# A change to a kernel

A Trainium2 kernel in Tile for eight cores. Each change is traced through the code before it is run; then its result is given, and at the end why.

## The inputs

From the reference program:

~~~python
kernel_name = 'mk_macaron_d1_jaxref_r8_beb9ea'
_drawn_inputs = setup_float32
def setup_float32(seed: int=0):
    np.random.seed(seed)
    _w = jnp.asarray
    def _L0_attn_setup():
        import jax, jax.numpy as jnp
        import numpy as np
        D_MODEL = 128
        N_HEAD = 16
        HEAD_DIM = D_MODEL // N_HEAD
        EPS = 1e-06
        B, T = (4, 128)
        def _eml(x, agg, eps=EPS):
            return jnp.log(jnp.abs(x) + eps) - jnp.log(agg + eps)
        def _split_heads(t):
            b, s, _ = t.shape
            return t.reshape(b, s, N_HEAD, HEAD_DIM).transpose(0, 2, 1, 3)
        key = jax.random.key(0)
        k0, k1, k2, k3 = jax.random.split(key, 4)
        x = jax.random.normal(k0, (B, T, D_MODEL), dtype=jnp.float32)
        bound = 0.1 / np.sqrt(D_MODEL)
        w_qkv = jax.random.uniform(k1, (3 * D_MODEL, D_MODEL), jnp.float32, -bound, bound)
        w_ky = jax.random.uniform(k2, (D_MODEL, D_MODEL), jnp.float32, -bound, bound)
        w_proj = jax.random.uniform(k3, (D_MODEL, D_MODEL), jnp.float32, -bound, bound)
        return {'x': x, 'w_qkv': w_qkv, 'w_ky': w_ky, 'w_proj': w_proj}
    _L0_attn_in = _L0_attn_setup()
    def _L0_ffn_setup():
        import jax, jax.numpy as jnp
        import numpy as np
        S, N, D, F, E = (256, 8, 128, 512, 8)
        STD = 0.02
        key = jax.random.key(0)
        ks = jax.random.split(key, 5)
        x = jax.random.normal(ks[0], (S, N, D), dtype=jnp.float32)
        Wg = jax.random.normal(ks[1], (E, D), dtype=jnp.float32) * STD
        W1 = jax.random.normal(ks[2], (E, F, D), dtype=jnp.float32) * STD
        b1 = jnp.zeros((E, F), dtype=jnp.float32)
        W2 = jax.random.normal(ks[3], (E, D, F), dtype=jnp.float32) * STD
        b2 = jnp.zeros((E, D), dtype=jnp.float32)
        return {'x': x, 'Wg': Wg, 'W1': W1, 'b1': b1, 'W2': W2, 'b2': b2}
    _L0_ffn_in = _L0_ffn_setup()
    _d = {'L0_attn_x': _L0_attn_in['x'], 'L0_attn_w_qkv': _L0_attn_in['w_qkv'], 'L0_attn_w_ky': _L0_attn_in['w_ky'], 'L0_attn_w_proj': _L0_attn_in['w_proj'], 'L0_ffn_Wg': _L0_ffn_in['Wg'], 'L0_ffn_W1': _L0_ffn_in['W1'], 'L0_ffn_b1': _L0_ffn_in['b1'], 'L0_ffn_W2': _L0_ffn_in['W2'], 'L0_ffn_b2': _L0_ffn_in['b2']}
    _x0 = _d['L0_attn_x']
    _d['L0_attn_x'] = jax.random.normal(jax.random.fold_in(jax.random.key(0), 1), (4, 512, 128), dtype=_x0.dtype)
    del _x0
    return _d
def setup_float32(seed=0):
    import zlib
    import numpy as np
    out = dict(_drawn_inputs(seed))
    spreads = {'L0_ffn_b1': (0.0, 0.8), 'L0_ffn_b2': (0.0, 0.457)}
    factors = {'L0_attn_w_qkv': 8.0,
     'L0_attn_w_ky': 8.0,
     'L0_attn_w_proj': 8.0,
     'L0_ffn_Wg': 2.965,
     'L0_ffn_W1': 5.925,
     'L0_ffn_W2': 5.367}
    for name, (base, spread) in spreads.items():
        noise = np.random.default_rng([zlib.crc32(name.encode()), seed]).standard_normal(out[name].shape)
        drawn = base * np.exp(spread * noise) if base else spread * noise
        out[name] = jnp.asarray(drawn.astype(out[name].dtype))
    for name, factor in factors.items():
        out[name] = (out[name] * factor).astype(out[name].dtype)
    return out
def setup_inputs():
    return {k: jnp.asarray(v).astype(jnp.bfloat16) for k, v in setup_float32(0).items()}
~~~

## The kernel

This version passes the check below. Parts that the changes do not touch are left out, as marked.

~~~python
import math
from concourse import mybir, bass
from concourse.libnrt import get_dma_mask_from_physical, logical_to_physical_core_id, PhysicalAddress
AF = mybir.ActivationFunctionType
ALU = mybir.AluOpType
AX = mybir.AxisListType
PSUM = bass.MemoryType.PSUM
BF = mybir.dt.bfloat16
F16 = mybir.dt.float16
F32 = mybir.dt.float32
I32 = mybir.dt.int32
# ... lines 12 to 19 stand in the diff
        "L0_attn_w_ky": ("hbm", None),
        "L0_ffn_W1": (("core_a", "core_b", "hbm"), None, None),
        "L0_ffn_W2": (("core_a", "core_b", "hbm"), None, None),
    }
def phys(arm, r):
    lg = arm.logical - arm.logical % 8 + r
    return logical_to_physical_core_id(lg % 128, arm.node_id_4, trn_type="TRN2")
def peer(arm, r):
    ph = phys(arm, r)
    pa = PhysicalAddress.from_phys(ph)
    return dict(pid=pa.pnc, routing_id=arm.pa.rid, dma_engine_mask=get_dma_mask_from_physical(arm.pa.phys, ph))
def incs(arm, srcs):
    return sum(bin(get_dma_mask_from_physical(phys(arm, s), arm.pa.phys)).count("1") for s in srcs)
ORDER = """
PQ0 Q0 PY0 PK.0 KYa KYb LY.000 K.0 PY1 EX.000 LY.001 KY1 V EX.001 LY.002 VA LY.011 CLIP.000 EX.002 CUM CLIP.001 MASK.000 EX.011
# ... lines 35 to 40 left out
ABS.110 LN.102 PV.100 ABS.111 LN.110 PV.102 NA LN.111 PV.110 PV.111 NB
# ... lines 42 to 45 left out
def kernel(tc, ins, outs):
    nc = tc.nc
    with tc.sbuf_pool(name="cst", bufs=1) as cst, tc.sbuf_pool(name="wk", bufs=2) as wk, \
            tc.sbuf_pool(name="eb", bufs=6) as eb, tc.sbuf_pool(name="gb", bufs=4) as gbp, \
            tc.tile_pool(name="ps", bufs=3, space=PSUM) as pp, tc.tile_pool(name="ps1", bufs=1, space=PSUM) as pp1, \
            tc.manual_schedule(engines={ET.PE, ET.Activation, ET.DVE, ET.Pool, ET.SP}):
        body(tc, nc, ins, outs, cst, wk, eb, gbp, pp, pp1)
def body(tc, nc, ins, outs, cst, wk, eb, gbp, pp, pp1):
    x = ins["L0_attn_x"]
    out = outs[0]
    ve, ac, te, gp = nc.vector, nc.scalar, nc.tensor, nc.gpsimd
    def big():
        return pp.tile([128, 2, 512], F32, name="big")
    def bank(n):
        return pp1.tile([128, 512], F32, name=n)
    W1 = cst.tile([128, 8, 512], BF, name="W1")
    W2 = cst.tile([128, 8, 512], BF, name="W2")
    xall = cst.tile([128, 2, 256], BF, name="xall")
    oall = cst.tile([128, 2, 2, 64], BF, name="oall")
    every = cst.tile([128, 8, 256], BF, name="every")
    w1n = cst.tile([128, 4, 128], BF, name="w1n")
    nc.sync.dma_start(out=w1n[:], in_=ins["L0_ffn_W1"][0].rearrange("(f c) d -> f c d", c=4))
    xb = cst.tile([128, 2, 128], BF, name="xb")
    nc.scalar.dma_start(out=xb[:], in_=x[0].rearrange("(p t) d -> p t d", t=2))
    ac.preload_act_table_set("natural_log_exp_and_others")
    wgn = cst.tile([8, 128], BF, name="wgn")
    nc.sync.dma_start(out=wgn[:], in_=ins["L0_ffn_Wg"][:, :])
# ... lines 73 to 79 stand in the diff
    dif = cst.tile([128, 128], F32, name="dif")
    gp.iota(dif[:], pattern=[[1, 128]], base=0, channel_multiplier=-1, allow_small_or_imprecise_dtypes=True)
    ones = cst.tile([128, 256], BF, name="ones")
    ve.memset(ones[:], 1.0)
# ... lines 84 to 95 stand in the diff
    def bank(n):
        return pp1.tile([128, 512], F32, name=n)
    ve.memset(b1z[:], 0.0)
    for i in range(2):
        nc.sync.dma_start(out=b1z[32 * i:32 * i + 8, :], in_=ins["L0_ffn_b1"][:, :])
    indf = cst.tile([128, 8], F32, name="indf")
    for i in range(4):
        gp.iota(indf[32 * i:32 * i + 32], pattern=[[1, 8]], base=0, channel_multiplier=-1, allow_small_or_imprecise_dtypes=True)
    iota8 = cst.tile([128, 8], F32, name="iota8")
    gp.iota(iota8[:], pattern=[[1, 8]], base=0, channel_multiplier=0, allow_small_or_imprecise_dtypes=True)
    iof = cst.tile([128, 8 * C2], F32, name="iof")
    gp.iota(iof[:], pattern=[[1, 8 * C2]], base=0, channel_multiplier=0, allow_small_or_imprecise_dtypes=True)
# ... lines 108 to 122 stand in the diff
    ve.tensor_scalar(out=identf[:], in0=dif[:], scalar1=0.0, scalar2=None, op0=ALU.is_equal)
    stri = cst.tile([128, 128], BF, name="stri")
    ve.tensor_scalar(out=stri[:], in0=dif[:], scalar1=0.0, scalar2=None, op0=ALU.is_gt)
    ind = cst.tile([128, 8, C2], BF, name="ind")
    ve.tensor_scalar(out=ind[:], in0=indf[:].unsqueeze(2).to_broadcast([128, 8, C2]), scalar1=0.0, scalar2=None, op0=ALU.is_equal)
    base = {}
    for c in (C1, C2):
        base[c] = cst.tile([128, 2, 8], BF, name="base%d" % c)
        ve.tensor_scalar(out=base[c][:], in0=iota8[:].unsqueeze(1).to_broadcast([128, 2, 8]), scalar1=c / 128.0, scalar2=None, op0=ALU.mult)
    io16 = cst.tile([128, 8 * C2], F16, name="io16")
    id16 = cst.tile([128, 128], F16, name="id16")
    utri = cst.tile([128, 128], BF, name="utri")
    cmf = cst.tile([128, 128], F32, name="cmf")
    cmc = cst.tile([128, 128], I32, name="cmc")
    cmi = cst.tile([128, 512], I32, name="cmi")
    cm2 = cst.tile([128, 384], I32, name="cm2")
    def transposes(v, srcs, idn=ident, w=128):
        for i, s in enumerate(srcs):
            te.transpose(out=v[0:s.shape[1], i * w:i * w + s.shape[0]], in_=s, identity=idn[0:s.shape[0], 0:s.shape[0]])
    def warm(o, n, rhs):
        for _ in range(n):
            te.matmul(o, lhsT=ident[:], rhs=rhs, start=True, stop=True, skip_group_check=True)
    def bigbf():
        return big()[:].rearrange("p a b -> p (a b)").bitcast(BF)
    def ln_stats(src):
        mv = wk.tile([128, 2, 2], F32, name="mv")
        st = wk.tile([128, 2, 6], F32, name="st")
        for t in range(2):
            ve.bn_stats(out=st[:, t, :], in_=src[:, t, :])
        for t in range(2):
            ve.bn_aggr(out=mv[:, t, :], in_=st[:, t, :])
        rs = wk.tile([128, 2], F32, name="rs")
        ac.activation(out=rs[:], in_=mv[:, :, 1], func=AF.Ln, bias=epsc[:])
        ac.activation(out=rs[:], in_=rs[:], func=AF.Exp, scale=-0.5)
        return mv, rs
    nc.sync.dma_start(out=wpn[:], in_=ins["L0_attn_w_proj"][:, :])
    def fill(n, h=None):
        o = bank("b")[:, 0:128] if h is None else h[:, 0, 384:512]
        for _ in range(n):
            te.matmul(o, lhsT=ident[:], rhs=ones[:, 0:128], start=h is None, stop=True, skip_group_check=True)
    fill(15)
    v, va1 = bigbf(), bigbf()
    transposes(v, [w1n[:, c, :] for c in range(2)])
    transposes(va1, [w1n[:, c, :] for c in range(2, 4)])
    xT0 = cst.tile([128, 256], F32, name="xT0")
    v2 = bigbf()
    transposes(v2, [xb[:, t, :] for t in range(2)])
# ... lines 170 to 174 left out
    ve.tensor_scalar(out=wgf[:], in0=wgn[:], scalar1=-1.0 / 128, scalar2=0.0, op0=ALU.mult, op1=ALU.add, accum_out=wgm[:])
    ac.activation(out=w1t[:, 0:256], in_=v[:, 0:256], func=AF.Copy)
    ve.tensor_copy(out=w1t[:, 256:512], in_=va1[:, 0:256])
    inc1 = cc.remote_dma_broadcast_einops(W1[:], w1t[:], remote_sem=cc.sems[0], repeat="R p f -> S p R f")
    ve.tensor_scalar(out=wgf[:], in0=wgn[:], scalar1=wgm[:], scalar2=None, op0=ALU.add)
    ac.activation(out=xT0[:], in_=v2[:, 0:256], func=AF.Copy)
    gp.memset(cmi[:], 0x7fffffff)
    gp.memset(cm2[:], 0x7fffffff)
    zer = cst.tile([128, 128], BF, name="zer")
    gp.memset(zer[:], 0.0)
    wpad = cst.tile([128, 3, 8, 32], BF, name="wpad")
    va = cst.tile([128, 4, 8, 9], BF, name="va")
    fill(6)
    wgp = bank("a")
    te.transpose(out=wgp[:, 0:8], in_=wgf[:], identity=identf[0:8, 0:8])
    fill(4)
    st0 = wk.tile([128, 2, 6], F32, name="st")
    ve.bn_stats(out=st0[:, 0, :], in_=xb[:, 0, :])
    ve.tensor_copy(out=wgt[:], in_=wgp[:, 0:8])
    ve.bn_stats(out=st0[:, 1, :], in_=xb[:, 1, :])
    mv0 = wk.tile([128, 2, 2], F32, name="mv")
    for t in range(2):
        ve.bn_aggr(out=mv0[:, t, :], in_=st0[:, t, :])
    ve.tensor_scalar(out=utri[:], in0=dif[:], scalar1=0.0, scalar2=None, op0=ALU.is_ge)
    ve.tensor_scalar(out=id16[:], in0=dif[:], scalar1=0.0, scalar2=None, op0=ALU.is_equal)
    ve.tensor_scalar(out=cmf[:], in0=utri[:], scalar1=-1.0, scalar2=None, op0=ALU.mult)
    ve.tensor_copy(out=io16[:], in_=iof[:])
    wgs = cst.tile([128, 2, 8], BF, name="wgs")
    ve.tensor_copy(out=wgs[:, 0, :], in_=wgt[:])
    ve.tensor_copy(out=cmc[:], in_=cmf[:])
    rs0 = wk.tile([128, 2], F32, name="rs")
    ac.activation(out=rs0[:], in_=mv0[:, :, 1], func=AF.Ln, bias=epsc[:])
    ac.activation(out=rs0[:], in_=rs0[:], func=AF.Exp, scale=-0.5)
    stats1 = (mv0, rs0)
    if True:
        def w2_transposes():
            v = bigbf()
            transposes(v, [w2n[:].rearrange("d (f c) -> d c f", c=4)[:, c, :] for c in range(4)])
            ac.activation(out=w2t[:], in_=v[:, 0:512], func=AF.Copy)
        def w2_broadcast():
            return cc.remote_dma_broadcast_einops(W2[:], w2t[:], remote_sem=cc.sems[1], repeat="R p f -> S p R f")
        def bias1(h, j, C):
            for c in range(4):
                for i in range(2):
                    r = slice(32 * i, 32 * i + 32)
                    te.matmul(h[:, i, c * C:(c + 1) * C], lhsT=b1z[r, :].rearrange("p (f c) -> p c f", c=4)[:, c, :], rhs=ind[r, 2 * j + i, 0:C],
                              start=(c == 0), stop=False, skip_group_check=True)
        def pre_bias(C):
            hs = [big(), big()]
            for j in range(2):
                bias1(hs[j], j, C)
            return hs
        def logits(xTt, C):
            lg, rk = bank("a"), bank("b")
            for t in range(2):
                te.matmul(lg[:, t * 8:t * 8 + 8], lhsT=xTt(t), rhs=wgt[:], start=(t == 0), stop=True, skip_group_check=True)
            te.matmul(rk[:, 0:16], lhsT=ones[:, 0:128], rhs=base[C][:].rearrange("p a b -> p (a b)"), start=True, stop=False, skip_group_check=True)
            return lg, rk
        def moe(src, xTt, dst, first, stats, hs, lr=None, make_src=None):
            C = C1 if first else C2
            NS = 8 * C
            H = NS // 2
            incw2 = None
            if first:
                lr = logits(xTt, C)
# ... lines 240 to 242 left out
            if not first:
                lz = wk.tile([128, 16], F32, name="lz")
                ac.activation(out=lz[:], in_=lg[:, 0:16], func=AF.Copy)
            mx = wk.tile([128, 2, 8], F32, name="mx")
            ix = wk.tile([128, 2, 8], U32, name="ix")
            oh = wk.tile([128, 2, 8], BF, name="oh")
            xn = wk.tile([128, 2, 128], BF, name="xn")
            def norm(t, eng):
                eng.tensor_scalar(out=xn[:, t, :], in0=src[:, t, :], scalar1=mv[:, t, 0:1], scalar2=rs[:, t:t + 1], op0=ALU.subtract, op1=ALU.mult)
            if first:
                mv, rs = stats
                hs = [big()]
                bias1(hs[0], 0, C)
                fill(6, hs[0])
            else:
                fill(7, hs[0])
            for t in range(2):
                ve.max(out=mx[:, t, :], in_=lg[:, t * 8:t * 8 + 8])
            for t in range(2):
                ve.max_index(out=ix[:, t, :], in_max=mx[:, t, :], in_values=lg[:, t * 8:t * 8 + 8])
            ve.tensor_tensor(out=oh[:], in0=iota8[:].unsqueeze(1).to_broadcast([128, 2, 8]), in1=ix[:, :, 0:1].to_broadcast([128, 2, 8]), op=ALU.is_equal)
            z = wk.tile([128, 2, 8], F32, name="zl")
            sl = wk.tile([128, 2], F32, name="sl")
# ... lines 266 to 268 left out
            def zops(eng):
                if not first:
                    for t in range(2):
                        gp.tensor_scalar(out=z[:, t, :], in0=lz[:, t * 8:t * 8 + 8], scalar1=mx[:, t, 0:1], scalar2=rs[:, t:t + 1], op0=ALU.subtract, op1=ALU.mult)
                    zf = z[:].rearrange("p a b -> p (a b)")
                    gp.tensor_tensor(out=zf, in0=etile[:], in1=zf, op=ALU.pow)
                    return
                for t in range(2):
                    eng.tensor_scalar(out=z[:, t, :], in0=lz[:, t * 8:t * 8 + 8], scalar1=mx[:, t, 0:1], scalar2=rs[:, t:t + 1], op0=ALU.subtract, op1=ALU.mult)
                ac.activation(out=z[:], in_=z[:], func=AF.Exp)
                ac.preload_act_table_set("gelu_and_others")
            def slots():
                for t in range(2):
                    ve.scalar_tensor_tensor(out=jk[:, t, :], in0=rk[:, t * 8:t * 8 + 8], scalar=1.0, in1=oh[:, t, :], op0=ALU.mult, op1=ALU.mult, accum_out=sl[:, t:t + 1])
            def place(i):
                for t in range(2):
                    ve.tensor_scalar(out=P[:, t, i * H:(i + 1) * H], in0=io16[:, i * H:(i + 1) * H], scalar1=sl[:, t:t + 1], scalar2=None, op0=ALU.is_equal)
            if first:
                norm(0, gp)
# ... lines 288 to 294 stand in the diff
                pid = nc.sync.partition_id()
# ... lines 296 to 302 stand in the diff
                make_src()
            te.matmul(rk[:, 0:8], lhsT=stri[:], rhs=oh[:, 0, :], start=False, stop=False, skip_group_check=True)
            te.matmul(rk[:, 8:16], lhsT=ones[:, 0:128], rhs=oh[:, 0, :], start=False, stop=False, skip_group_check=True)
            te.matmul(rk[:, 8:16], lhsT=stri[:], rhs=oh[:, 1, :], start=False, stop=False, skip_group_check=True)
            for t in range(2):
                te.matmul(rk[:, 16:24], lhsT=ones[:, 0:128], rhs=oh[:, t, :], start=False, stop=True, skip_group_check=True)
            if first:
                hs.append(big())
                bias1(hs[1], 1, C)
                fill(7, hs[0])
            else:
                fill(11, hs[0])
# ... lines 315 to 330 stand in the diff
                mv = wk.tile([128, 2, 2], F32, name="mv")
                st = wk.tile([128, 2, 6], F32, name="st")
                for t in range(2):
                    ve.bn_stats(out=st[:, t, :], in_=src[:, t, :])
# ... lines 335 to 351 stand in the diff
            X = lambda i: xdp[0] if i == 0 else xdp[1][:, 0, :]
            for i in range(2):
                for t in range(2):
                    te.matmul(X(i)[:, 0:H], lhsT=xn[:, t, :], rhs=P[:, t, i * H:(i + 1) * H], start=(t == 0), stop=(t == 1))
            xd = wk.tile([128, 2, H], BF, name="xd")
            for i in range(2):
                for q in range(2):
                    o, w = xd[:, i, q * 2 * C:(q + 1) * 2 * C], X(i)[:, q * 2 * C:(q + 1) * 2 * C]
                    if i == 0 or not first:
                        ve.tensor_copy(out=o, in_=w)
                    else:
                        ac.activation(out=o, in_=w, func=AF.Copy)
            xdf = xd[:].rearrange("p a b -> p (a b)")
            if first:
                gp.memset(wpad[:].rearrange("p a b c -> p (a b c)"), 0.0)
                gp.memset(va[:].rearrange("p a b c -> p (a b c)"), 1.0)
                cc.wait_inc(cc.sems[0], inc1, acquire=[W1[:]])
                cc.wait_inc(cc.sems[1], incw2, acquire=[W2[:]])
            gs = []
            def mat1(j):
                if j >= 2:
                    hs.append(big())
                    bias1(hs[j], j, C)
                for i in range(2):
                    e = 2 * j + i
                    for c in range(4):
                        te.matmul(hs[j][:, i, c * C:(c + 1) * C], lhsT=W1[:, e, c * 128:(c + 1) * 128], rhs=xdf[:, e * C:(e + 1) * C],
                                  start=False, stop=(c == 3), skip_group_check=True)
                g = gbp.tile([128, 2, 4 * C], BF, name="g")
                if j == 3:
                    for i in range(2):
                        ac.activation(out=g[:, i, :], in_=hs[j][:, i, 0:4 * C], func=AF.Gelu)
# ... lines 384 to 417 stand in the diff
            ve.reciprocal(out=pr[:], in_=pr[:])
            mat1(1)
            mat1(2)
            mat1(3)
            rv = nc.values_load(ci[0:1, 0:1], engines=(ET.PE, ET.Activation, ET.DVE), min_val=0, max_val=256)
            def copy(on_ve, o, i):
                if on_ve:
# ... lines 425 to 455 stand in the diff
                ohf = wk.tile([128, 2, 8], F32, name="ohf")
                ve.tensor_copy(out=ohf[:], in_=oh[:])
                vo = bigbf()
                transposes(vo, [oh[:, t, :] for t in range(2)])
                ohT = wk.tile([8, 256], BF, name="ohT")
                ve.tensor_copy(out=ohT[:], in_=vo[0:8, 0:256])
                vx = bigbf()
                xm = wk.tile([128, 2, 8, 128], BF, name="xm")
                for t in range(2):
                    for e in range(8):
                        ve.tensor_scalar(out=xm[:, t, e, :], in0=xn[:, t, :], scalar1=ohf[:, t, e:e + 1], scalar2=None, op0=ALU.mult)
                transposes(vx, [xm[:, t, e, :] for e in range(8) for t in range(2)])
                xmT = wk.tile([128, 8, 256], BF, name="xmT")
                ve.tensor_copy(out=xmT[:].rearrange("p a b -> p (a b)"), in_=vx[:, 0:2048])
                h = big()
                for c in range(4):
                    o = h[:, c // 2, (c % 2) * 256:(c % 2) * 256 + 256]
                    te.matmul(o, lhsT=b1z[0:8, :].rearrange("p (f c) -> p c f", c=4)[:, c, :], rhs=ohT[:], start=(c % 2 == 0), stop=False, skip_group_check=True)
                    for e in range(8):
                        te.matmul(o, lhsT=W1[:, e, c * 128:(c + 1) * 128], rhs=xmT[:, e, :], start=False, stop=(e == 7), skip_group_check=True)
                g = gbp.tile([128, 4, 256], BF, name="gd", bufs=1)
                ac.activation(out=g[:].rearrange("p a b -> p (a b)"), in_=h[:].rearrange("p a b -> p (a b)"), func=AF.Gelu)
                if first:
                    ac.preload_act_table_set("natural_log_exp_and_others")
                bs = bank("a")
                acc = wk.tile([128, 2, 128], F32, name="acc")
                for t in range(2):
                    te.matmul(bs[:, t * 128:(t + 1) * 128], lhsT=ohT[:, t * 128:(t + 1) * 128], rhs=b2z[:], start=(t == 0), stop=True, skip_group_check=True)
                ve.tensor_copy(out=acc[:].rearrange("p a b -> p (a b)"), in_=bs[:, 0:256])
                for t in range(2):
                    y = big()
                    for c in range(4):
                        for k in range(2):
                            te.matmul(y[:, k, :], lhsT=g[:, c, t * 128:(t + 1) * 128], rhs=W2[:, 4 * k:4 * k + 4, c * 128:(c + 1) * 128],
                                      start=(c == 0), stop=(c == 3))
                    for e in range(8):
                        ve.scalar_tensor_tensor(out=acc[:, t, :], in0=y[:, e // 4, (e % 4) * 128:(e % 4) * 128 + 128], scalar=ohf[:, t, e:e + 1],
                                                in1=acc[:, t, :], op0=ALU.mult, op1=ALU.add)
                    ve.scalar_tensor_tensor(out=dst[:, t, :], in0=acc[:, t, :], scalar=pr[:, t:t + 1], in1=src[:, t, :], op0=ALU.mult, op1=ALU.add)
        x1 = cst.tile([128, 2, 128], F32, name="x1")
        moe(xb, lambda t: xT0[:, t * 128:(t + 1) * 128], x1, True, stats1, None)
        v = bigbf()
        transposes(v, [wqn[:, i, :] for i in range(4)])
        wv = cst.tile([128, 64], BF, name="wv")
        for i, j in ((0, 0), (3, 2), (1, 1)):
            ac.activation(out=wpad[:, j, :, 0:8], in_=v[:, i * 128:i * 128 + 64].rearrange("p (h j) -> p h j", j=8), func=AF.Copy)
        v2 = bigbf()
        transposes(v2, [wpn[:]])
        wpt = cst.tile([128, 128], BF, name="wpt")
        mv = wk.tile([128, 2, 2], F32, name="mv")
        st = wk.tile([128, 2, 6], F32, name="st")
        rs = wk.tile([128, 2], F32, name="rs")
        xn = wk.tile([128, 2, 128], BF, name="xn")
        xnT = cst.tile([128, 256], BF, name="xnT")
        xnTr = xnT[:].rearrange("d (p t) -> d t p", t=2)
        for t in range(2):
            ve.bn_stats(out=st[:, t, :], in_=x1[:, t, :])
            ve.bn_aggr(out=mv[:, t, :], in_=st[:, t, :])
            ac.activation(out=rs[:, t:t + 1], in_=mv[:, t, 1:2], func=AF.Ln, bias=epsc[:])
            ac.activation(out=rs[:, t:t + 1], in_=rs[:, t:t + 1], func=AF.Exp, scale=-0.5)
        for t in range(2):
            ve.tensor_scalar(out=xn[:, t, :], in0=x1[:, t, :], scalar1=mv[:, t, 0:1], scalar2=rs[:, t:t + 1], op0=ALU.subtract, op1=ALU.mult)
        fill(16)
        v0, v1 = bank("a")[:].bitcast(BF), bigbf()
        transposes(v0, [xn[:, 0, :]])
        ac.activation(out=xnTr[:, 0, :], in_=v0[:, 0:128], func=AF.Copy)
        transposes(v1, [xn[:, 1, :]])
        ve.tensor_copy(out=xnTr[:, 1, :], in_=v1[:, 0:128])
        for arm in tc.SwitchCoreId([ET.Pool], n=512):
            r = arm.logical % 8
            for d in (r ^ 1, r):
                cc.remote_dma(xall[:, r & 1, :], xnT[:], remote_sem=cc.sems[2], **peer(arm, d))
            cc.wait_inc(cc.sems[2], incs(arm, (r, r ^ 1)), acquire=[xall[:]])
        ac.activation(out=wv[:], in_=v[:, 256:320], func=AF.Copy)
        ac.activation(out=wpt[:], in_=v2[:, 0:128], func=AF.Copy)
        v = big()
        x1T = cst.tile([128, 256], F32, name="x1T")
        for t in range(2):
            te.transpose(out=v[:, 0, t * 128:(t + 1) * 128], in_=x1[:, t, :], identity=identf[:])
        ac.activation(out=x1T[:], in_=v[:, 0, 0:256], func=AF.Copy)
        ve.tensor_tensor(out=wgs[:, 1, :], in0=wgt[:], in1=wgs[:, 0, :], op=ALU.subtract)
        for o in (cmi[:, 0:128], cm2[:, 0:128], cm2[:, 256:384]):
            ve.tensor_tensor(out=o, in0=o, in1=cmc[:], op=ALU.bitwise_and)
        wpp = bank("b")
        wps = cst.tile([128, 2, 8], BF, name="wps")
        for i in range(2):
            te.matmul(wpp[:, 0:8], lhsT=wpn[:], rhs=wgs[:, i, :], start=(i == 0), stop=(i == 1))
        ve.tensor_copy(out=wps[:, 0, :], in_=wpp[:, 0:8])
        ve.tensor_tensor(out=wps[:, 1, :], in0=wpp[:, 0:8], in1=wps[:, 0, :], op=ALU.subtract)
        xa = xall[:].rearrange("p a b -> p (a b)")
        scale = 1.0 / math.sqrt(8.0)
# ... lines 547 to 549 left out
        def proj(o, j, s):
            te.matmul(o, lhsT=wpad[:, j, 4 * s:4 * s + 4, :].rearrange("p a b -> p (a b)"), rhs=xa, start=True, stop=True)
# ... lines 552 to 561 left out
        R = {}
        def key(c):
            return '%d%d%d' % c
        def scores(c, lhs, rhs):
            s, pr, kk = c
            p = big()
            for kt, col, n in KT[kk]:
                for m in range(2):
                    hh = 2 * pr + m
                    te.matmul(p[:, m, col:col + n], lhsT=lhs[32 * hh:32 * hh + 32, s, kt * 128:(kt + 1) * 128],
                              rhs=rhs[32 * hh:32 * hh + 32, s, kt * 128:512], start=(col == 0), stop=True, skip_group_check=True)
            return p
        def diag(t, kk):
            if kk < 2:
                gp.affine_select(out=t[:, :, 0:128], in_=t[:, :, 0:128], compare_op=ALU.is_ge, fill=0.0, base=0,
                                 pattern=[[0, 2], [1, 128]], channel_multiplier=-1)
            else:
                dv = t[:].rearrange("p m (b c) -> p m b c", b=2)[:, :, :, 0:128]
                gp.affine_select(out=dv, in_=dv, compare_op=ALU.is_ge, fill=0.0, base=0,
                                 pattern=[[0, 2], [0, 2], [1, 128]], channel_multiplier=-1)
# ... lines 582 to 589 left out
        def t_EX(c):
            n = WD[c[2]]
            R['e', c] = e = eb.tile([128, 2, 512], BF, name="e")
            ac.activation(out=e[:, :, 0:n], in_=R['ly', c][:, :, 0:n], func=AF.Exp)
# ... lines 594 to 610 left out
        def spread(eng, s, qt, h, n):
            eng.tensor_copy(out=cbx[:, s, qt, h], in_=c1[:, s, qt, h].unsqueeze(3).to_broadcast([128, 4, n, 32]))
        def t_CA(g):
            s, pr = g
            h = slice(2 * pr, 2 * pr + 2)
            recips(s, h)
            spread(ve, s, slice(0, 4), h, 2)
        def t_CA1():
            recips(1, slice(0, 4))
        def t_CX1():
            spread(gp, 1, slice(0, 4), slice(0, 4), 4)
        def spread_t(s, h, rows):
            R['ct', s] = ct = bank("a")
            for qt in range(4):
                te.matmul(ct[rows, qt * 128:(qt + 1) * 128], lhsT=cbx[:, s, qt, h, :].rearrange("p a b -> p (a b)"),
                          rhs=ident[:], start=(qt == 0), stop=True, skip_group_check=True)
        def t_CT(g):
            s, pr = g
            spread_t(s, slice(2 * pr, 2 * pr + 2), slice(64 * pr, 64 * pr + 64))
        def t_CT1():
            spread_t(1, slice(0, 4), slice(0, 128))
        def t_CB(g):
            s, pr = g
            h = slice(64 * pr, 64 * pr + 64)
            ve.tensor_tensor(out=qc[h, s, :], in0=qT[h, s, :], in1=R['ct', s][h, :], op=ALU.mult)
        def t_CB1():
            ve.tensor_tensor(out=qc[:, 1, :], in0=qT[:, 1, :], in1=R['ct', 1][:, :], op=ALU.mult)
        def t_Z(c):
            R['zp', c] = scores(c, kT, qc)
        def t_ABS(c):
# ... lines 641 to 644 left out
            if key(c) in ABS_ACT:
                ac.activation(out=z[:, :, 0:n], in_=zp[:, :, 0:n], func=AF.Abs)
            else:
                msk = (cmi[:, 0:n] if kk < 2 else cm2[:]).unsqueeze(1).to_broadcast([128, 2, n])
# ... lines 649 to 651 left out
        def t_LN(c):
            n = WD[c[2]]
            R['w', c] = w = gbp.tile([128, 2, 512], BF, name="w")
            ac.activation(out=w[:, :, 0:n], in_=R['z', c][:, :, 0:n], func=AF.Ln, bias=1.0)
        def t_PV(c):
            s, pr, kk = c
            for m, kt, qt, col in blocks(c):
                h = 4 * s + 2 * pr + m
                first = False
                if h < 6:
                    o = R['av'][:, qt * 72 + h * 9:qt * 72 + h * 9 + 9]
                else:
                    if 'av2' not in R:
                        R['av2'] = bank("a")
                        first = True
                    o = R['av2'][:, qt * 18 + m * 9:qt * 18 + m * 9 + 9]
                te.matmul(o, lhsT=R['w', c][:, m, col:col + 128], rhs=va[:, kt, h, :], start=first, stop=(kk == 2), skip_group_check=True)
        def evac(n, o, i):
            if n in EVAC_ACT:
                ac.activation(out=o, in_=i, func=AF.Copy)
            else:
                ve.tensor_copy(out=o, in_=i)
        def t_PQ0():
            R['pq0'] = bank("a")
            proj(R['pq0'][:], 0, 0)
        def t_PY0():
            R['py0'] = bank("b")
            proj(R['py0'][:], 2, 0)
        def t_Q0():
            ac.activation(out=qT[:, 0, :], in_=R['pq0'][:], func=AF.Copy, scale=scale)
# ... lines 682 to 685 left out
        def t_PQ1():
            R['pq1'] = big()
            proj(R['pq1'][:, 0, :], 0, 1)
        def t_PY1():
            R['py1'] = big()
            proj(R['py1'][:, 0, :], 2, 1)
        def t_Q1():
            if 'Q1' in EVAC_ACT:
                ac.activation(out=qT[:, 1, :], in_=R['pq1'][:, 0, :], func=AF.Copy, scale=scale)
            else:
                ve.tensor_scalar(out=qT[:, 1, :], in0=R['pq1'][:, 0, :], scalar1=scale, scalar2=None, op0=ALU.mult)
        def t_KY1():
            evac('KY1', kyT[:, 1, :], R['py1'][:, 0, :])
        def t_PK(s):
            R['pk', s] = big()
# ... lines 701 to 703 left out
        def t_V():
            R['av'] = bank("b")
            te.matmul(R['av'][:, 0:320], lhsT=zer[:], rhs=xa[:, 0:320], start=True, stop=False, skip_group_check=True)
            R['pv'] = p = bank("a")
            for t in range(4):
                te.matmul(p[:, t * 64:(t + 1) * 64], lhsT=xa[:, t * 128:(t + 1) * 128], rhs=wv[:], start=(t == 0), stop=True, skip_group_check=True)
        def t_VA():
            ve.tensor_copy(out=va[:, :, :, 0:8].rearrange("p a b c -> p (a b) c"), in_=R['pv'][:, 0:256].rearrange("p (a c) -> p a c", c=8))
        def t_CUM():
            R['pc'] = pc = bank("a")
            for qt in range(4):
                for kt in range(qt + 1):
                    te.matmul(pc[:, qt * 72:(qt + 1) * 72], lhsT=utri[:] if kt == qt else ones[:, 0:128], rhs=va[:, kt].rearrange("p a b -> p (a b)"),
                              start=(qt == 0 and kt == 0), stop=(kt == qt), skip_group_check=True)
# ... lines 718 to 721 left out
        def t_DL():
            ac.activation(out=dl[:], in_=c0[:].rearrange("p a b c -> p (a b c)"), func=AF.Ln, scale=EPS, bias=1.0)
        def t_ND():
            gp.tensor_tensor(out=nd[:].rearrange("p a b c -> p (a b) c"), in0=cum[:].rearrange("p a b c -> p (a b) c"),
                             in1=dl[:].unsqueeze(2).to_broadcast([128, 32, 9]), op=ALU.mult)
            gp.tensor_scalar(out=nd[:, :, :, 8], in0=nd[:, :, :, 8], scalar1=EPS, scalar2=None, op0=ALU.add)
        osb = cst.tile([128, 4, 8, 8], BF, name="osb")
        rd = cst.tile([128, 4, 8], F32, name="rd")
        def finish(h, n, av):
            ve.tensor_tensor(out=nd[:, :, h, :], in0=nd[:, :, h, :], in1=av, op=ALU.add)
            ve.reciprocal(out=rd[:, :, h], in_=nd[:, :, h, 8])
            ve.tensor_tensor(out=osb[:, :, h, :], in0=nd[:, :, h, 0:8], in1=rd[:, :, h].unsqueeze(3).to_broadcast([128, 4, n, 8]), op=ALU.mult)
        def t_NA():
            finish(slice(0, 6), 6, R['av'][:, 0:288].rearrange("p (a b c) -> p a b c", a=4, b=8)[:, :, 0:6, :])
        def t_NB():
            finish(slice(6, 8), 2, R['av2'][:, 0:72].rearrange("p (a b c) -> p a b c", a=4, b=2))
        fns = {k[2:]: f for k, f in locals().items() if k.startswith('t_')}
        lastpv = [i for i, n in enumerate(ORDER) if n[:2] == 'PV'][-4:]
        fb = None
        for i, n in enumerate(ORDER):
            f, _, a = n.partition('.')
            a = tuple(int(d) for d in a)
            fns[f](*((a[0],) if len(a) == 1 else (a,) if a else ()))
            if i in lastpv:
                fb = fb or big()
                for _ in range(4):
                    te.matmul(fb[:, 0, 0:128], lhsT=ident[:], rhs=ones[:, 0:128], start=True, stop=True, skip_group_check=True)
        for arm in tc.SwitchCoreId([ET.Pool], n=512):
            r = arm.logical % 8
            for d in (r ^ 1, r):
                for i in range(2):
# ... lines 753 to 759 stand in the diff
        transposes(v, [oall[:, t].rearrange("p a b -> p (a b)") for t in range(2)])
        oT = wk.tile([128, 256], BF, name="oT")
        ve.tensor_copy(out=oT[:], in_=v[:, 0:256])
        oTr = oT[:].rearrange("d (p t) -> d t p", t=2)
        for t in range(2):
            for i in range(2):
                te.matmul(lr[0][:, t * 8:t * 8 + 8], lhsT=oTr[:, t, :], rhs=wps[:, i, :], start=False, stop=True, skip_group_check=True)
        p = big()
        for t in range(2):
            te.matmul(p[:, 1, t * 128:(t + 1) * 128], lhsT=oTr[:, t, :], rhs=wpt[:], start=(t == 0), stop=True, skip_group_check=True)
        x2 = cst.tile([128, 2, 128], F32, name="x2")
        def make_x2():
# ... lines 772 to 777 stand in the diff
~~~

## The check

Each version is built for the chip and then run in the instruction-level simulator with its race detector on. The run must end, and the outputs must be finite and agree with the reference within bounds. A version can fail by a data race, a semaphore race, a deadlock, NaN or inf, wrong values, a read of memory that it has not written, or a refusal by the build. The simulator fills memory that was never written with NaN and refuses most reads of bytes that still belong to an earlier tile. Tile gives a tile its slot at its first write; tiles of one tag take their slots in the order in which the code first writes them, while other ready work may be reordered; a deadlock over slots is found when the kernel is built. The race detector takes semaphore waits and drains, with what follows from them, as order. Queue order serves between TensorE's matmuls and transposes, except in the row-tile case below; on another engine it does not order a compute instruction's write after an earlier compute instruction's read, whatever the distance. It also counts as data races, when nothing orders them, two engines on one PSUM bank and 32-partition quadrant, reads included; two matmuls from different row tiles of one tiling mode into one bank and quadrant; and two Pool instructions in which different Q7 cores both read or both write the same 16 partitions, the cores being counted from each operand's start partition. A wait on an engine's compute instruction covers its earlier compute instructions. Most reads of SBUF or PSUM bytes last written under another tensor's name are refused, padding included.

## Change 1, to the kernel above

~~~diff
--- before.py
+++ after.py
@@ -12,8 +12,8 @@
 U32 = mybir.dt.uint32
 ET = mybir.EngineType
 EPS = 1e-6
-CM = 96
 C1, C2 = 64, 80
+CX = C2 - 64
 def input_shard_spec():
     return {
         "L0_attn_x": (("core_a", "core_b"), "hbm", None),
@@ -73,7 +73,6 @@
     w2n = cst.tile([128, 512], BF, name="w2n")
     nc.sync.dma_start(out=w2n[:], in_=ins["L0_ffn_W2"][0])
     b1z = cst.tile([128, 512], BF, name="b1z")
-    ysb = cst.tile([128, 8, 128], BF, name="ysb")
     b2z = cst.tile([8, 128], BF, name="b2z")
     wpn = cst.tile([128, 128], BF, name="wpn")
     wqn = cst.tile([64, 4, 128], BF, name="wqn")
@@ -84,12 +83,12 @@
     ident = cst.tile([128, 128], BF, name="ident")
     ve.tensor_scalar(out=ident[:], in0=dif[:], scalar1=0.0, scalar2=None, op0=ALU.is_equal)
     with tc.collective(replica_groups=[list(range(8))],
-                       shared_outs=[W1[:], W2[:], xall[:], oall[:], every[:]], sems=5) as cc:
+                       shared_outs=[W1[:], W2[:], xall[:], oall[:], every[:]], sems=6) as cc:
         body2(tc, nc, ins, out, cst, wk, eb, gbp, pp, pp1, cc, locals())
 def body2(tc, nc, ins, out, cst, wk, eb, gbp, pp, pp1, cc, L):
     W1, W2, xall, oall, every = (L[k] for k in ("W1", "W2", "xall", "oall", "every"))
-    w1n, xb, wgn, w2n, b1z, b2z, ysb, wpn, wqn, dif, ones, ident = (L[k] for k in (
-        "w1n", "xb", "wgn", "w2n", "b1z", "b2z", "ysb", "wpn", "wqn", "dif", "ones", "ident"))
+    w1n, xb, wgn, w2n, b1z, b2z, wpn, wqn, dif, ones, ident = (L[k] for k in (
+        "w1n", "xb", "wgn", "w2n", "b1z", "b2z", "wpn", "wqn", "dif", "ones", "ident"))
     ve, ac, te, gp = nc.vector, nc.scalar, nc.tensor, nc.gpsimd
     def big():
         return pp.tile([128, 2, 512], F32, name="big")
@@ -108,15 +107,14 @@
     pidx = {}
     pidx[C1] = cst.tile([128, 4], F32, name="pidx64")
     gp.iota(pidx[C1][:], pattern=[[2 * C1, 4]], base=0, channel_multiplier=1, allow_small_or_imprecise_dtypes=True)
-    for c in (C2,):
-        pidx[c] = cst.tile([128, 8], F32, name="pidx%d" % c)
-        gp.memset(pidx[c][:], -1.0)
-        gp.iota(pidx[c][0:c], pattern=[[c, 8]], base=0, channel_multiplier=1, allow_small_or_imprecise_dtypes=True)
-        gp.iota(pidx[c][CM:CM + 1], pattern=[[c, 8]], base=C2, channel_multiplier=0, allow_small_or_imprecise_dtypes=True)
+    pidx[C2] = cst.tile([128, 6], F32, name="pidx80")
+    gp.memset(pidx[C2][:], -1.0)
+    for i in range(2):
+        gp.iota(pidx[C2][64 * i:64 * i + 64, 0:4], pattern=[[2 * C2, 4]], base=C2 * i, channel_multiplier=1, allow_small_or_imprecise_dtypes=True)
+    for i in range(4):
+        gp.iota(pidx[C2][32 * i:32 * i + CX, 4:6], pattern=[[4 * C2, 2]], base=C2 * i + 64, channel_multiplier=1, allow_small_or_imprecise_dtypes=True)
     etile = cst.tile([128, 16], F32, name="etile")
-    mhalf = cst.tile([128, 2], F32, name="mhalf")
     gp.memset(etile[:], math.e)
-    gp.memset(mhalf[:], -0.5)
     epsc = cst.tile([128, 1], F32, name="epsc")
     ve.memset(epsc[:], 1e-5)
     identf = cst.tile([128, 128], F32, name="identf")
@@ -288,7 +286,6 @@
                 incw2 = w2_broadcast()
                 gp.memset(wqn[0:1, 3, 0:2], 0.0)
                 gp.memset(b2z[0:1, 0:2], 0.0)
-                gp.memset(ysb[64:CM].rearrange("p a b -> p (a b)"), 0.0)
                 gp.memset(wqn[0:1, 0:3, 0:2], 0.0)
                 nc.sync.dma_start(out=wqn[:, 3, :], in_=ins["L0_attn_w_ky"][:, :])
                 nc.sync.dma_start(out=b2z[:], in_=ins["L0_ffn_b2"][:, :])
@@ -296,7 +293,6 @@
                 half = pid % 2
                 nc.sync.dma_start(out=wqn[:, 0:3, :],
                                   in_=ins["L0_attn_w_qkv"][:, :].rearrange("(b h r) d -> r b h d", b=3, h=2)[:, :, bass.ds(half, 1), :].squeeze(2))
-                nc.sync.dma_start(out=ysb[CM:CM + 1], in_=ins["L0_ffn_b2"][:, :].unsqueeze(0))
                 zops(ve)
                 norm(1, ve)
             else:
@@ -315,16 +311,23 @@
             slots()
             cm = wk.tile([128, 1], F32, name="cm")
             ve.tensor_reduce(out=cm[:], in_=rk[:, 16:24], axis=AX.X, op=ALU.max)
-            NR = 2 * C if first else CM + 1
-            NB = 2 * C if first else CM
-            slb = wk.tile([128, 2, NR], F16, name="slb%d" % C)
-            if not first:
-                gp.tensor_scalar(out=slb[:, :, CM], in0=ix[:, :, 0], scalar1=float(C), scalar2=float(C2), op0=ALU.mult, op1=ALU.add)
-            gp.tensor_copy(out=slb[:, :, 0:NB], in_=sl[:].unsqueeze(2).to_broadcast([128, 2, NB]))
+            slb = wk.tile([128, 2, 128], F16, name="slb")
+            gp.tensor_copy(out=slb[:], in_=sl[:].unsqueeze(2).to_broadcast([128, 2, 128]))
             s16 = wk.tile([128, 256], F16, name="s16")
-            def slot_rows(bc):
-                for t in range(2):
-                    te.matmul(bc[0:NR, t * 128:(t + 1) * 128], lhsT=slb[:, t, :], rhs=id16[:], start=(t == 0), stop=True, skip_group_check=True)
+            ohT = wk.tile([8, 256], BF, name="ohT1")
+            def slot_rows():
+                bc = bank("a")
+                for t in range(2):
+                    te.matmul(bc[:, t * 128:(t + 1) * 128], lhsT=slb[:, t, :], rhs=id16[:], start=(t == 0), stop=True, skip_group_check=True)
+                vo = bank("b")[:].bitcast(BF) if first else bigbf()
+                transposes(vo, [oh[:, t, :] for t in range(2)])
+                return bc, vo
+            def slot_copies(bc, vo):
+                if first:
+                    ve.tensor_copy(out=s16[:], in_=bc[:, 0:256])
+                else:
+                    ac.activation(out=s16[:], in_=bc[:, 0:256], func=AF.Copy)
+                ac.activation(out=ohT[:], in_=vo[0:8, 0:256], func=AF.Copy)
             if first:
                 place(0)
             else:
@@ -335,17 +338,14 @@
                 for t in range(2):
                     ve.bn_aggr(out=mv[:, t, :], in_=st[:, t, :])
                 rs = wk.tile([128, 2], F32, name="rs")
-                gp.tensor_scalar(out=rs[:], in0=mv[:, :, 1], scalar1=1e-5, scalar2=None, op0=ALU.add)
-                gp.tensor_tensor(out=rs[:], in0=rs[:], in1=mhalf[:], op=ALU.pow)
-                bc = bank("b")
-                slot_rows(bc)
-                fill(9, hs[0])
-                ac.activation(out=s16[0:CM + 1, :], in_=bc[0:CM + 1, 0:256], func=AF.Copy)
+                ac.activation(out=rs[:], in_=mv[:, :, 1], func=AF.Ln, bias=epsc[:])
+                ac.activation(out=rs[:], in_=rs[:], func=AF.Exp, scale=-0.5)
+                ac.preload_act_table_set("gelu_and_others")
+                sr = slot_rows()
+                fill(7, hs[0])
                 place(0)
-                nb = wk.tile([128, 1], F32, name="nb")
-                ve.scalar_tensor_tensor(out=nb[:], in0=mv[:, 1, 0:1], scalar=-1.0, in1=rs[:, 1:2], op0=ALU.mult, op1=ALU.mult)
-                ac.activation(out=xn[:, 1, :], in_=src[:, 1, :], func=AF.Identity, bias=nb[:], scale=rs[:, 1:2])
                 norm(0, ve)
+                norm(1, ve)
                 zops(gp)
             place(1)
             xdp = [bank("b"), big()]
@@ -384,34 +384,32 @@
                 else:
                     ac.activation(out=g[:], in_=hs[j][:, :, 0:4 * C], func=AF.Gelu)
                 gs.append(g)
-            def mat2(j, i, o, own=False):
-                for c in range(4):
-                    te.matmul(o, lhsT=gs[j][:, i, c * C:(c + 1) * C], rhs=W2[:, 2 * j + i, c * 128:(c + 1) * 128], start=(c == 0 and (own or i == 0)), stop=(c == 3),
-                              skip_group_check=True)
             def mat2_pair(j, o):
                 for c in range(4):
                     for i in range(2):
-                        te.matmul(o[C * i:C * i + C, 0:128], lhsT=gs[j][:, i, c * C:(c + 1) * C], rhs=W2[:, 2 * j + i, c * 128:(c + 1) * 128],
+                        te.matmul(o[64 * i:64 * i + 64, 0:128], lhsT=gs[j][:, i, c * C:c * C + 64], rhs=W2[:, 2 * j + i, c * 128:(c + 1) * 128],
                                   start=(c == 0), stop=(c == 3), skip_group_check=True)
+            def mat2_quad(q, o):
+                te.matmul(o[:, 0:128], lhsT=zer[:], rhs=ident[:], start=True, stop=False, skip_group_check=True)
+                for c in range(4):
+                    for i in range(4):
+                        j, k = 2 * q + i // 2, i % 2
+                        te.matmul(o[32 * i:32 * i + CX, 0:128], lhsT=gs[j][:, k, c * C + 64:(c + 1) * C], rhs=W2[:, 4 * q + i, c * 128:(c + 1) * 128],
+                                  start=False, stop=(c == 3), skip_group_check=True)
             def comb(cb, e, y):
                 for t in range(2):
-                    te.matmul(cb[:, t * 128:(t + 1) * 128], lhsT=PT[0:NR, e, t * 128:(t + 1) * 128], rhs=y[0:NR, e, :],
-                              start=(e == 0 and t == 0), stop=(e == NG - 1 and not first), skip_group_check=True)
+                    te.matmul(cb[:, t * 128:(t + 1) * 128], lhsT=PT[:, e, t * 128:(t + 1) * 128], rhs=y[:, e, :],
+                              start=(e == 0 and t == 0), stop=False, skip_group_check=True)
             mat1(0)
             if first:
-                bc = bank("a")
-                slot_rows(bc)
-                ve.tensor_copy(out=s16[:], in_=bc[:, 0:256])
-                vo = bank("b")[:].bitcast(BF)
-                transposes(vo, [oh[:, t, :] for t in range(2)])
-                ohT = wk.tile([8, 256], BF, name="ohT1")
-                ac.activation(out=ohT[:], in_=vo[0:8, 0:256], func=AF.Copy)
+                sr = slot_rows()
+            slot_copies(*sr)
             ci = wk.tile([128, 1], I32, name="ci")
             ve.tensor_copy(out=ci[:], in_=cm[:])
-            NG = 4 if first else 8
+            NG = 4 if first else 6
             PT = wk.tile([128, NG, 256], BF, name="PT%d" % NG)
             for e in range(NG):
-                ve.tensor_scalar(out=PT[0:NR, e, :], in0=s16[0:NR, :], scalar1=pidx[C][0:NR, e:e + 1], scalar2=None, op0=ALU.is_equal)
+                ve.tensor_scalar(out=PT[:, e, :], in0=s16[:], scalar1=pidx[C][:, e:e + 1], scalar2=None, op0=ALU.is_equal)
             pr = wk.tile([128, 2], F32, name="pr")
             ve.tensor_reduce(out=se[:], in_=z[:], axis=AX.X, op=ALU.add)
             ve.tensor_scalar(out=pr[:], in0=se[:], scalar1=2.0, scalar2=None, op0=ALU.mult)
@@ -425,31 +423,19 @@
                     ve.tensor_copy(out=o, in_=i)
                 else:
                     ac.activation(out=o, in_=i, func=AF.Copy)
+            yb = cst.tile([128, NG, 128], BF, name="yb%d" % NG)
+            for k, w, v in ([(0, "a", 1), (1, "b", 1), (2, "big", 1), (3, "big", 0)] if first else
+                            [(0, "a", 1), (1, "b", 1), (4, "big", 1), (2, "big", 1), (3, "a", 0), (5, "big", 1)]):
+                o = big()[:, 0, :] if w == "big" else bank(w)
+                mat2_pair(k, o) if k < 4 else mat2_quad(k - 4, o)
+                copy(v, yb[:, k, :], o[:, 0:128])
             if first:
-                y64 = cst.tile([128, 4, 128], BF, name="y64")
-                for j in range(4):
-                    o = bank("ab"[j]) if j < 2 else big()[:, 0, :]
-                    mat2_pair(j, o)
-                    copy(j % 2 == 1, y64[:, j, :], o[:, 0:128])
                 ac.preload_act_table_set("natural_log_exp_and_others")
-                yc = bank("b")
-                for e in range(4):
-                    comb(yc, e, y64)
-                for t in range(2):
-                    te.matmul(yc[:, t * 128:(t + 1) * 128], lhsT=ohT[:, t * 128:(t + 1) * 128], rhs=b2z[:], start=False, stop=True, skip_group_check=True)
-            else:
-                ys = [bank("a"), bank("b"), big()[:, 0, :]]
-                for j in range(3):
-                    for i in range(2):
-                        mat2(j, i, ys[j][0:C, i * 128:(i + 1) * 128])
-                    copy(j % 2 == 1, ysb[0:C, 2 * j:2 * j + 2, :].rearrange("p a b -> p (a b)"), ys[j][0:C, 0:256])
-                y3 = [big()[:, 0, :], bank("a")]
-                for i in range(2):
-                    mat2(3, i, y3[i][0:C, 0:128], True)
-                    copy(i == 0, ysb[0:C, 6 + i, :], y3[i][0:C, 0:128])
-                yc = bank("b")
-                for e in range(8):
-                    comb(yc, e, ysb)
+            yc = bank("b")
+            for k in range(NG):
+                comb(yc, k, yb)
+            for t in range(2):
+                te.matmul(yc[:, t * 128:(t + 1) * 128], lhsT=ohT[:, t * 128:(t + 1) * 128], rhs=b2z[:], start=False, stop=True, skip_group_check=True)
             for t in range(2):
                 ve.scalar_tensor_tensor(out=dst[:, t, :], in0=yc[:, t * 128:(t + 1) * 128], scalar=pr[:, t:t + 1], in1=src[:, t, :], op0=ALU.mult, op1=ALU.add)
             with tc.If(rv > C, preferred_fallthrough_block=False):
@@ -753,7 +739,6 @@
                     cc.remote_dma(oall[:, i, r & 1, :], osb[:, 2 * (d & 1) + i].rearrange("p a b -> p (a b)"),
                                   remote_sem=cc.sems[3], **peer(arm, d))
             cc.wait_inc(cc.sems[3], 2 * incs(arm, (r, r ^ 1)), acquire=[oall[:]])
-        ac.preload_act_table_set("gelu_and_others")
         hs = pre_bias(C2)
         lr = logits(lambda t: x1T[:, t * 128:(t + 1) * 128], C2)
         v = bigbf()
@@ -772,6 +757,11 @@
             ve.tensor_tensor(out=x2[:], in0=x1[:], in1=p[:, 1, 0:256].rearrange("p (t d) -> p t d", t=2), op=ALU.add)
         x3 = cst.tile([128, 2, 128], BF, name="x3")
         moe(x2, None, x3, False, None, hs, lr, make_x2)
-        inc5 = cc.remote_dma_broadcast_einops(every[:], x3[:].rearrange("p a b -> p (a b)"), remote_sem=cc.sems[4], repeat="R p f -> S p R f")
-        cc.wait_inc(cc.sems[4], inc5, acquire=[every[:]])
-    nc.sync.dma_start(out=out[:, :, :].rearrange("b s d -> (b s) d").rearrange("(r p t) d -> p r (t d)", r=8, t=2), in_=every[:])
+        HP = 64
+        for i in range(2):
+            r = slice(HP * i, HP * i + HP)
+            inc5 = cc.remote_dma_broadcast_einops(every[r], x3[r].rearrange("p a b -> p (a b)"), remote_sem=cc.sems[4 + i], repeat="R p f -> S p R f")
+        for i in range(2):
+            r = slice(HP * i, HP * i + HP)
+            cc.wait_inc(cc.sems[4 + i], inc5, acquire=[every[r]])
+            (nc.sync, nc.scalar)[i].dma_start(out=out[:, :, :].rearrange("b s d -> (b s) d").rearrange("(r p t) d -> p r (t d)", r=8, t=2)[r], in_=every[r])
~~~

### Trace

1. Hunks in order.
- `CM` goes, `CX = C2 - 64` = 16.
- `ysb` and its memset and DMA go.
- The collective gets `sems=6`.
- `pidx[C2]` becomes [128, 6], filled by one memset and six iotas. `mhalf` goes.
- `slb` becomes [128, 2, 128] for both calls. `slot_rows` now allocates `bc` in bank "a" and `vo` in bank "b" (first) or `bigbf()` (second). The evacuations move to `slot_copies`.
- The second call's `rs` moves from Pool to ACT Ln/Exp, and `norm(1, ve)` replaces an ACT Identity.
- `mat2` goes; `mat2_pair` uses 64-column pieces; `mat2_quad` is new.
- `NG` becomes 6 in the second call, `yb` replaces `y64`/`ysb`, and the bias matmul by `ohT` runs in both calls.
- The final broadcast is split into two halves, with semaphores 4 and 5 and two output DMAs.

2. Removed names. `CM`, `NR`, `NB`, `mhalf`, `ysb` and `mat2` have no remaining use in the printed text: `comb` and `PT` now use all 128 rows, and the only `ALU.pow` shown takes `etile`. `b2z` is loaded in the first call and its rows serve the bias matmul in both. Nothing dangles.

3. Do the slot numbers agree? A token's slot is `e*C + rank`. Pair column k, partition 64i+p holds 160k + 80i + p; for k=0, i=1, p=3 this is 83 = expert 1, rank 3. For k=3, i=1, p=63 it is 480+80+63 = 623 = 7*80+63. Quad column 4+q, partition 32i+p holds 320q + 80i + 64 + p; for q=1, i=3, p=15 this is 320+240+79 = 639, the last slot. The `channel_multiplier` counts from the slice start, as `indf` needs for its row tiles. The other partitions of columns 4 and 5 stay at -1, which no slot equals. All values stay below 2048, exact in F16. The indices agree.

4. Pool overlap. The memset writes partition 64 on core 4, and the iota starting at 64 writes it on core 0, so a completion wait is needed. Both accesses go through one tile, `pidx[C2]`, with overlapping bytes; Tile tracks WAW on a tile and generates the semaphores. The six iotas write disjoint bytes among themselves: columns 0:4 on two halves, 4:6 on four separate 16-partition groups. No pair among them overlaps in bytes.

5. `mat2_quad` accumulation. `lhsT=zer[:]`, `start=True` covers all four quadrants of the bank, writing zero and setting the bits. The later matmuls have 16 output columns at partitions 0, 32, 64, 96 with `start=False`, so they add to zero. Rows 16 to 31 of each quadrant stay zero, so `yb` is finite there. K is 128 everywhere, so only column tiles differ; the Trainium skill's PSUM page permits column tiles in one bank, on disjoint partitions. `mat2_pair` starts two disjoint quadrant pairs, so neither `start` clears the other's bits.

6. The bias matmul. `ohT` is [8, 256], `b2z` is [8, 128]; the last two matmuls into `yc` close with `stop=True`. Previously the second call took bias from row `CM`; it is now added once. The arithmetic holds.

7. PSUM slots in the second call. `pp` has `bufs=3` and one tag, "big". Code order:
- `hs = pre_bias(C2)` makes `hs = [big(), big()]`, and `bias1` writes both: slots 0 and 1.
- `v = bigbf()` takes slot 2; its read into `oT` is written next.
- `p = big()` takes slot 2 after `v`; `make_x2` reads it, and `make_src()` runs before the rank matmuls.
- `sr = slot_rows()` then runs with `first` False, so `vo = bigbf()` takes slot 2, written by `transposes`.
- `xdp = [bank("b"), big()]`: its second tile is written by the `X(1)` matmuls and needs a fourth slot or a release.

8. Which of the three can be released before the `X(1)` matmuls? `hs[0]` is last read by the Gelu of `mat1(0)`. `hs[1]` is last read by the Gelu of `mat1(1)`. `vo` is read by `ac.activation(out=ohT[:], in_=vo[0:8, 0:256], func=AF.Copy)` inside `slot_copies`. That is called only at `slot_copies(*sr)`, written after `mat1(0)`. So all three slots are live at the write of `xdp[1]`.

9. Does the cycle close? `mat1(0)` reads `xdf[:, e*C:...]` for e = 0 and 1, columns 0 to 159, which lie in the i = 0 half of `xd` (H = 320). Its true data need is thus `xdp[0]` only. But the PE stream has the `X(1)` matmuls ahead of the `mat1(0)` matmuls in the code, and they wait for a slot. ACT has the Gelu of `hs[0]` ahead of the `s16` and `ohT` copies. So: `X(1)` on PE waits for the release of `vo` or `hs[0]`; the `ohT` copy on ACT stands behind the Gelu; the Gelu waits for `mat1(0)` on PE, which stands behind `X(1)`. That is a cycle over program order.

10. Could reordering undo it? The `ohT` copy depends only on the transposes, so a scheduler free to move ACT work could emit it ahead of the Gelu. The kernel opens `tc.manual_schedule(engines={ET.PE, ET.Activation, ET.DVE, ET.Pool, ET.SP})`, which names both engines of the cycle and reads as holding their written order. `ORDER` is hand-laid in the same spirit. The replaced code evacuated `bc` from bank "b" with an ACT copy right after `slot_rows(bc)`, before `xdp`, and it used no "big" slot there.

11. Contrast with the first call. `vo` is in bank "b", `slot_rows()` runs after `mat1(0)`, and `slot_copies` follows at once; `hs[0]`, `hs[1]` and `xdp[1]` fill the three slots exactly. No cycle there. In the second call bank "a" for `bc` is free of `lg` by then (`lz`, `mx` and `ix` are written earlier), so that tag adds no second cycle.

12. The final halves. Semaphore 4 serves rows 0 to 63 and 5 serves 64 to 127; both transfers have equal shape, so the one `inc5` fits both. Each output DMA reads `every[r]` after the `wait_inc` that acquires the same rows. One semaphore per transfer avoids mixing partial counts.

13. Weighing. Indices, accumulation and semaphores close. The "big" tag in the second call holds `hs[0]`, `hs[1]` and `vo` when `xdp[1]` is to be written, and every release stands behind that write on PE or ACT. The forecast is a slot deadlock found at the build; the remaining doubt is whether the schedule may hoist the `ohT` copy.

Verdict before the run: it deadlocks (chance of passing: 10 in 100).

### Result

The version deadlocked.

~~~text
concourse.bass_interp.DeadlockException: Deadlock detected!
Tile big_5372 (needed by I-5375, InstMatmult from kernel.py::355) is waiting for a slot of tag 'big' (without tag= or offset=, a tile's tag is its name) of pool 'ps' (bufs=3); all of that tag's slots are held by big_5254, big_5255, big_5352.
If the tiles on a line above must be live at the same time, raise bufs= for their tag or give some of them another tag.
Core 0, ins I-5376, InstMatmult from kernel.py::355 deadlocked waiting for instruction I-5375, InstMatmult from kernel.py::355 to start in instruction I-5376
Core 0, ins I-5380, InstTensorCopy from kernel.py::361 deadlocked waiting for instruction I-5376, InstMatmult from kernel.py::355 to complete in instruction I-5380
Core 0, ins I-5381, InstTensorCopy from kernel.py::361 deadlocked waiting for instruction I-5376, InstMatmult from kernel.py::355 to complete in instruction I-5381
Core 0, ins I-5381, InstTensorCopy from kernel.py::361 deadlocked waiting for instruction I-5380, InstTensorCopy from kernel.py::361 to start in instruction I-5381
Core 0, ins I-5382, InstMatmult from kernel.py::378 deadlocked waiting for instruction I-5376, InstMatmult from kernel.py::355 to start in instruction I-5382
Core 0, ins I-5383, InstMatmult from kernel.py::378 deadlocked waiting for instruction I-5382, InstMatmult from kernel.py::378 to start in instruction I-5383
Core 0, ins I-5384, InstMatmult from kernel.py::378 deadlocked waiting for instruction I-5383, InstMatmult from kernel.py::378 to start in instruction I-5384
Core 0, ins I-5385, InstMatmult from kernel.py::378 deadlocked waiting for instruction I-5384, InstMatmult fro
~~~

## Trying a fix

Steps 7 to 9 found it: big_5372 is `xdp[1]`, needed by I-5375 at line 355; big_5254, big_5255 and big_5352 are `hs[0]`, `hs[1]` and `vo`. A repair must read `vo` before the Gelu on ACT; moving `slot_copies` keeps bank "b" for `xdp[0]`.

~~~diff
--- before.py
+++ after.py
@@ -342,5 +342,5 @@
                 ac.activation(out=rs[:], in_=rs[:], func=AF.Exp, scale=-0.5)
                 ac.preload_act_table_set("gelu_and_others")
-                sr = slot_rows()
+                slot_copies(*slot_rows())
                 fill(7, hs[0])
                 place(0)
@@ -403,6 +403,5 @@
             mat1(0)
             if first:
-                sr = slot_rows()
-            slot_copies(*sr)
+                slot_copies(*slot_rows())
             ci = wk.tile([128, 1], I32, name="ci")
             ve.tensor_copy(out=ci[:], in_=cm[:])
~~~

ACT now reads `bc` and `vo` before any Gelu, and both need only PE work written ahead of the `X(1)` matmuls, so the slot of `vo` comes free for `xdp[1]`. Later tiles find slots as each Gelu finishes. The first call keeps its order. What remains is a fault that the deadlock hid: the 16-column tiles of `mat2_quad`, or the split broadcast. Neither shows an error in the code, so a pass is likely. Chance of passing: 85 in 100.

The patched version passed the check.

The run confirms that the patch cures the fault: the slots suffice, and the check reports no second fault. It gives up only the late evacuation that the change gave the second call, and moves nothing but those two ACT copies. The cause's "A repair must read `vo` before the Gelu on ACT" is too strong: `vo` could also lie in columns of `bc`'s tile in bank "a" that `bc` leaves unused. Bank "b" would not do with the late copies, because `xdp[0]` would then wait for `vo`. The patched version was not run on a chip.

## Why change 1 failed

The deciding rule is that pool "ps" gives the tag "big" three slots, and a fourth tile can be written only after a release that does not itself stand behind that write. The `bufs=3` in the code and the message both show it. Before the change, the second call evacuated `bc` from bank "b" on ACT before `xdp`, and it took no third "big" slot for one-hot transposes there.

On a chip. The build stops while the instructions are being ordered, so no program exists and nothing reaches a chip.

The trace in hindsight. The forecast was right, and steps 7 to 9 decided it.

Step 10's doubt about hoisting the `ohT` copy is settled by the result: it was not hoisted. That step guessed at what `manual_schedule` holds.

Step 4 stops at bytes, but the check counts Q7 cores on partitions: the four-column iota from partition 64 puts core 2 on partitions 96 to 111, where the two-column iota from 96 puts core 0. The patched version keeps those lines, and the check reports nothing there.

The deadlock does not test steps 3 to 6 and 12. The patched version keeps their lines and passes.

To carry over. When a change gives a short-lived PSUM tile the tag of the long-lived ones and moves its evacuation later, count the live tiles of that tag against `bufs` at the next first write, and check that a release does not stand behind that write on any engine.
